# A change to a kernel

A Trainium2 kernel in raw Bass for eight cores. Each change is traced through the code before it is run; then its result is given, and at the end why.

## The inputs

From the reference program:

~~~python
kernel_name = 'mk_recurrent_d1_jaxref_4096_6a0637'
def setup_inputs(seed: int = 0):
    np.random.seed(seed)
    _w = jnp.asarray
    def _L0_attn_setup():
        import math
        import jax, jax.numpy as jnp
        import numpy as np
        B, T, E = (2, 2048, 4096)
        H, HKV = (32, 8)
        DH = E // H
        G = H // HKV
        ROPE_THETA = 500000.0
        ROPE_FACTOR = 32.0
        HI_FREQ_FACTOR = 4.0
        LO_FREQ_FACTOR = 1.0
        ORIG_CTX = 8192
        def _rope_cos_sin(t_len):
            inv_freq = 1.0 / ROPE_THETA ** (jnp.arange(0, DH, 2, dtype=jnp.float32) / DH)
            wavelen = 2.0 * math.pi / inv_freq
            cut_lo = ORIG_CTX / HI_FREQ_FACTOR
            cut_hi = ORIG_CTX / LO_FREQ_FACTOR
            inv_freq = jnp.where(wavelen > cut_hi, inv_freq / ROPE_FACTOR, inv_freq)
            smooth = (ORIG_CTX / wavelen - LO_FREQ_FACTOR) / (HI_FREQ_FACTOR - LO_FREQ_FACTOR)
            smoothed = (1.0 - smooth) * inv_freq / ROPE_FACTOR + smooth * inv_freq
            is_medium = ~(wavelen < cut_hi) & ~(wavelen > cut_lo)
            inv_freq = jnp.where(is_medium, smoothed, inv_freq)
            pos = jnp.arange(t_len, dtype=jnp.float32)
            freqs = pos[:, None] * inv_freq[None, :]
            emb = jnp.concatenate([freqs, freqs], axis=-1)
            return (jnp.cos(emb), jnp.sin(emb))
        def _rotate_half(x):
            x1, x2 = jnp.split(x, 2, axis=-1)
            return jnp.concatenate([-x2, x1], axis=-1)
        key = jax.random.key(seed)
        kx, kq, kk, kv, ko = jax.random.split(key, 5)
        w = lambda k, shape: jax.random.normal(k, shape, jnp.float32) * 0.02
        return {'x': jax.random.normal(kx, (B, T, E), jnp.float32), 'Wq': w(kq, (E, E)), 'Wk': w(kk, (HKV * DH, E)), 'Wv': w(kv, (HKV * DH, E)), 'Wo': w(ko, (E, E))}
    _L0_attn_in = _L0_attn_setup()
    def _L0_ffn_setup():
        import jax, jax.numpy as jnp
        import numpy as np
        ALPHA = 32
        R = 16
        SCALING = ALPHA / R
        key = jax.random.key(seed)
        k1, k2, k3, k4 = jax.random.split(key, 4)
        B_, S, D = (4, 2048, 4096)
        H, r, O = (8, R, 4096)
        x = jax.random.normal(k1, (B_, S, D), dtype=jnp.float32)
        A = jax.random.normal(k2, (H, r, D), dtype=jnp.float32) * 0.02
        Bm = jax.random.normal(k3, (H, O, r), dtype=jnp.float32) * 0.02
        Wr = jax.random.normal(k4, (H, D), dtype=jnp.float32) * 0.02
        br = jnp.zeros((H,), dtype=jnp.float32)
        return {'x': x, 'A': A, 'B': Bm, 'Wr': Wr, 'br': br}
    _L0_ffn_in = _L0_ffn_setup()
    _d = {
        "L0_attn_x": _L0_attn_in["x"],
        "L0_attn_Wq": _L0_attn_in["Wq"],
        "L0_attn_Wk": _L0_attn_in["Wk"],
        "L0_attn_Wv": _L0_attn_in["Wv"],
        "L0_attn_Wo": _L0_attn_in["Wo"],
        "L0_ffn_A": _L0_ffn_in["A"],
        "L0_ffn_B": _L0_ffn_in["B"],
        "L0_ffn_Wr": _L0_ffn_in["Wr"],
        "L0_ffn_br": _L0_ffn_in["br"],
    }
    _x0 = _d["L0_attn_x"]
    _d["L0_attn_x"] = jax.random.normal(jax.random.fold_in(jax.random.key(seed), 1), (8, 2048, 4096), dtype=_x0.dtype)
    del _x0
    return _d
~~~

## The kernel

This version passes the check below. Parts that the changes do not touch are left out, as marked.

~~~python
import math
import numpy as np
from contextlib import ExitStack
import concourse.bass as bass
import concourse.mybir as mybir
from concourse.bass_utils import run_bass_kernel_spmd
F32 = mybir.dt.float32
BF16 = mybir.dt.bfloat16
AF = mybir.ActivationFunctionType
ALU = mybir.AluOpType
AX = mybir.AxisListType
CSHIFT = 12.0
ISQ = 1.0 / math.sqrt(128.0)
LN_EPS = 1e-5
T, E, HKV, GQ = 2048, 4096, 8, 4
NEC = E // 128
TBL = T // 128
TCH = T // 512
NJ = T // 128
NS = HKV * GQ
LAG = 2
NXS = 8
AWN = 136
NVB = 6
WV_BEFORE = [0, 0, 2, 4, 6, 7, 8] + [8] * (TBL - 6)
UNITS = [("v", 0, tb) for tb in range(TBL)]
# ... lines 27 to 30 left out
N_DENSE = 1
UNITS += [("q", 1, tc) for tc in range(TCH)]
HEAD_UNITS = {0: list(range(U_Q1 + N_DENSE, U_Q1 + TCH))}
# ... lines 34 to 41 left out
NU = len(UNITS)
VST, ROPED, _r, _v = {}, {}, 0, [0, 0]
for _u, (_k, _, _) in enumerate(UNITS):
    if _k == "v":
        _v[_u % 2] += 1
    else:
        _r += 1
    VST[_u], ROPED[_u] = _v[_u % 2], _r
SLICES = [("k", 0), ("q", 0), ("a", 0), ("q", 1)]
for _hg in range(2, NS):
    if _hg % GQ == 0:
        SLICES.append(("k", _hg // GQ))
    SLICES.append(("q", _hg))
SLICES += [("o", eb) for eb in range(NEC)]
SIDX = {s: i for i, s in enumerate(SLICES)}
UEND = {}
# ... lines 58 to 60 left out
def sl_pieces(s):
    return [(s[0], s[1], q) for q in range(5 if s[0] == "a" else 4)]
PIECES = sl_pieces(("k", 0)) + sl_pieces(("q", 0))
PIECES += [("cos", 0, 0), ("cos", 0, 1), ("sin", 0, 0), ("sin", 0, 1)]
PIECES += [("v", 1, q) for q in range(16)]
PIECES += sl_pieces(("a", 0)) + sl_pieces(("q", 1))
N_A = len(PIECES)
HEAD_CASTS = {}
for _hg in range(NS):
# ... lines 70 to 72 left out
    elif _hg % GQ == GQ - 1:
        _i = SIDX[("q", _hg + 1)]
        _p = sl_pieces(SLICES[_i]) + sl_pieces(SLICES[_i + 1])
        _at = (2, 5, 7, 10, 13, 17, 19, 22)
    else:
        _i = SIDX[("q", _hg + 1)]
        _p = sl_pieces(SLICES[_i + 1])
        _at = (5, 10, 13, 19)
        if _hg == NS - 2:
            _at = (5, 10, 14, 19)
        if _hg == NS - 3:
            _p = [_p[0], ("b", 0, 0), _p[1], ("b", 0, 1), _p[2], _p[3]]
            _at = (2, 5, 10, 13, 17, 20)
    for _a, _x in zip(_at, _p):
        HEAD_CASTS[(_hg, _a)] = len(PIECES)
        PIECES.append(_x)
N_H = len(PIECES)
PIECES += [("b", 0, 2), ("b", 0, 3)]
N_B = len(PIECES)
for _eb in range(2, NEC):
    PIECES += sl_pieces(("o", _eb))
PIDX = {p: i for i, p in enumerate(PIECES)}
def p_slot(p):
    if p < N_A:
        return p % 2
    if p < N_H:
        return 0
    return p - N_H if p < N_B else PIECES[p][2]
P_SEQ, P_PREV, _cnt, _last = [], [], [0, 0, 0, 0], [None] * 4
for _p in range(len(PIECES)):
    _s = p_slot(_p)
    _cnt[_s] += 1
    P_SEQ.append(_cnt[_s])
    P_PREV.append(_last[_s])
    _last[_s] = _p
TILES = []
for _hg in range(NS):
    TILES += [(_hg, "A", 0, 0), (_hg, "B", 0, 0)]
    if _hg:
        TILES += [(_hg - 1, "D", 3, 0)]
    for _tq in range(1, 4):
        TILES += [(_hg, "A", _tq, 0), (_hg, "B", _tq, 0), (_hg, "F", _tq, 0), (_hg, "D", _tq - 1, 0)]
        TILES += [(_hg, "F", _tq, f) for f in range(1, 2 * _tq)]
TILES += [(NS - 1, "D", 3, 0)]
NT = len(TILES)
PR, MK, LASTP, D_AT = [], [], {}, {}
_pr = _mk = 0
for _n, (_hg, _kd, _tq, _f) in enumerate(TILES):
    PR.append(_pr)
    if _kd == "D":
        D_AT[4 * _hg + _tq] = _n
    else:
        _pr += 1
        _mk += _kd in "AB"
        LASTP[4 * _hg + _tq] = _n
    MK.append(_mk)
LAST_OF = {n: ck for ck, n in LASTP.items()}
H_FIRST = {}
# ... lines 131 to 134 left out
def place(n):
    hg = max(h for h in range(NS) if H_FIRST[h] <= n)
    return hg, n - H_FIRST[hg]
PLACE = [place(n) for n in range(NT)]
EXPR = {"A": (128, 1024), "B": (256, 640), "F": (0, 1024)}
def parts(kd, tq, f):
    if kd == "A":
        return [(4 * tq, 512, 512, 0), (4 * tq + 1, 128, 384, 128)]
    if kd == "B":
        return [(4 * tq + 2, 256, 256, 256), (4 * tq + 3, 512, 128, 384)]
    return [(2 * f, 0, 512, 0), (2 * f + 1, 512, 512, 0)]
FILL, U_SLOT = [], {}
for _hg in range(NS):
    _mm = [(u, c) for u in HEAD_UNITS[_hg] for c in range(NEC)]
    _n = 24 if _hg else 23
    for _i in range(_n):
        _a, _b = len(_mm) * _i // _n, len(_mm) * (_i + 1) // _n
# ... lines 152 to 155 left out
U_AT = {}
for _u, _n in U_SLOT.items():
    U_AT[_n] = _u
OUNITS = [(eb, tc) for eb in range(NEC) for tc in range(TCH)]
NO = len(OUNITS)
O_END = {eb: TCH * (eb + 1) for eb in range(NEC)}
NOF = 2
NCB = (NS - 2) // 5
CTX_TILES = ((6, 8, 10, 12, 14, 16), (17, 19, 21, 23, 25, 27), (29, 31, 33, 35, 37, 39), (41, 42, 43, 44, 45, 46))
CTX_AT = {}
# ... lines 166 to 169 left out
OFILL = [[] for _ in range(NT + LAG)]
_mm = [(u, c) for u in range(NOF) for c in range(NS - 2)]
for _i in range(20):
    OFILL[H_FIRST[NS - 1] + 3 + _i] = _mm[46 * _i // 20:46 * (_i + 1) // 20]
OFILL[NT - 2] = OFILL[NT - 2] + _mm[46:]
def build_nc():
# ... lines 176 to 188 left out
    identf = dtt("identf", [128, 128], F32, kind="ExternalInput").ap()
    cmaskf = dtt("cmaskf", [128, 256], F32, kind="ExternalInput").ap()
    vscr = dtt("vscr", [HKV, 128, T], BF16, kind="Internal").ap()
    lowd = dtt("lowd", [128, T], BF16, kind="Internal").ap()
    ctxs = dtt("ctxs", [TCH, 128, NS * 512], BF16, kind="Internal").ap()
    outT = dtt("outT", [E, T], F32, kind="ExternalOutput").ap()
    with ExitStack() as ctx:
        BASE = (nc.sbuf_base + 31) // 32 * 32
        ST = BASE + 131072
        R = ST + 8192
        CN = R + 71680
        def at(name, off, cols, dt):
            return nc.alloc_sbuf_tensor_at(name, [128, cols], dt, offset=off)
        def sem(name):
            return ctx.enter_context(nc.semaphore(name))
        big = at("big", BASE, NEC * T, BF16)
        wvst = at("wvst", BASE + 65536, 16384, F32)
        st = [at("st0", ST, 1024, F32), at("st1", ST + 4096, 1024, F32),
              at("st2", R + 25088, 1024, F32), at("st3", R + 29184, 1024, F32)]
        xs = [at("xs%d" % i, o, 1024, F32) for i, o in enumerate(
            (ST, ST + 4096, R + 59904, R + 64000, R, R + 4096, R + 8192, R + 12288))]
        xn = [at("xn%d" % i, R + 16896 + 2048 * i, 1024, BF16) for i in range(4)]
        wv = at("wv", R + 25088, 16384, BF16)
        cstage = at("cstage", R + 8192, 384, F32)
        kb = [at("kb0", R, T, BF16), at("kb1", R + 25088, T, BF16)]
        qb = [at("qb0", R + 4096, T, BF16), at("qb1", R + 29184, T, BF16)]
        wb = [at("wb0", R + 59904, NEC * AWN, BF16), at("wb1", R + 8192, NEC * AWN, BF16)]
        cosb = at("cosb", R + 16896, T, BF16)
        sinb = at("sinb", R + 20992, T, BF16)
        vb = [at("vb0", R + 33280, T, BF16), at("vb1", R + 37376, T, BF16)]
        pT = [at("pT%d" % i, R + 41472 + 2048 * i, 1024, BF16) for i in range(4)]
        sacc = [at("sacc0", R + 49664, 1024, F32), at("sacc1", ST + 4096, 1024, F32)]
        hi = at("hi", R + 53760, 512, BF16)
        lo = at("lo", R + 54784, 512, BF16)
        rd = at("rd", R + 55808, 512, F32)
        ev = [at("ev%d" % i, R + 57856 + 1024 * i, 512, BF16) for i in range(2)]
        evs = at("evs", R + 68608, 512, BF16)
# ... lines 226 to 229 left out
        bcb = [at("bcb0", R, 2048, BF16), at("bcb1", R + 16896, 2048, BF16)]
        xr = [at("xr%d" % i, R + (4096, 6144, 20992, 23040)[i], 512, F32) for i in range(4)]
        gs = [at("gs%d" % i, R + 41472 + 2048 * i, 512, F32) for i in range(4)]
        ob = [at("ob%d" % i, R + 49664 + 2048 * i, 512, F32) for i in range(4)]
        idb = at("idb", CN, 128, BF16)
        cm2 = at("cm2", CN + 256, 256, BF16)
# ... lines 236 to 243 left out
        C_EPS, C_SH, C_MV, C_LN, C_RS, C_NM = 0, 1, 2, 6, 8, 10
        S = [ctx.enter_context(nc.psum_tensor("S%d" % i, [128, 1024], F32)) for i in range(2)]
        P = [ctx.enter_context(nc.psum_tensor("P%d" % i, [128, 512], F32)) for i in range(2)]
        C = [ctx.enter_context(nc.psum_tensor("C%d" % i, [128, 512], F32)) for i in range(2)]
        Cb = [c.bitcast(BF16) for c in C]
        def sbank(k):
            return S[k // 2][:, (k % 2) * 512:(k % 2) * 512 + 512]
        def vbank(u):
            return sbank(u - 2) if 2 <= u < NVB else P[u % 2][:, :]
        def obank(u):
            return P[u % 6][:, :] if u % 6 < 2 else sbank(u % 6 - 2)
        c_ld, c_cast = sem("c_ld"), sem("c_cast")
        x_ld = [sem("x_ld%d" % i) for i in range(NXS)]
        st_d, mv_d = sem("st_d"), sem("mv_d")
        ln_d, rs_d, nm_d = sem("ln_d"), sem("rs_d"), sem("nm_d")
        nv, na = sem("nv"), sem("na")
        tr_mm, tr_ev = sem("tr_mm"), sem("tr_ev")
        wv_ld = [sem("wv_ld%d" % i) for i in range(8)]
        wv_c = sem("wv_c")
        w_ld = [sem("w_ld%d" % i) for i in range(4)]
        w_cast = sem("w_cast")
        pj_mm, pj_ev = sem("pj_mm"), sem("pj_ev")
        v_st = [sem("v_st0"), sem("v_st1")]
        v_ld = [sem("v_ld0"), sem("v_ld1")]
        sw_ld = sem("sw_ld")
        rope_m, rope_d = sem("rope_m"), sem("rope_d")
        aw_mm = sem("aw_mm")
        rt_lg, rt_mx, rt_ex = sem("rt_lg"), sem("rt_mx"), sem("rt_ex")
        rt_rc, rt_sc, lb_d = sem("rt_rc"), sem("rt_sc"), sem("lb_d")
        lt_mm, lt_ev = sem("lt_mm"), sem("lt_ev")
        lw_st, lw_ld = sem("lw_st"), sem("lw_ld")
        sc_mm, act_d, mk_d = sem("sc_mm"), sem("act_d"), sem("mk_d")
        pv_mm = sem("pv_mm")
        sum_d, cb_d, h_d, hl_d = sem("sum_d"), sem("cb_d"), sem("h_d"), sem("hl_d")
        rd_d, cx_d = sem("rd_d"), sem("cx_d")
        ct_st = [sem("ct_st0"), sem("ct_st1")]
        b_ld = [sem("b_ld%d" % i) for i in range(TCH)]
        g_mm, g_act = sem("g_mm"), sem("g_act")
        o_mm, o_mul, o_add = sem("o_mm"), sem("o_mul"), sem("o_add")
        xr_ld = [sem("xr_ld%d" % i) for i in range(4)]
        o_st = [sem("o_st%d" % i) for i in range(4)]
        def bigb(tb, c):
            o = (tb // 4) * NEC * 512 + c * 512 + (tb % 4) * 128
            return big[:, o:o + 128]
        def bigc(tc, c):
            o = tc * NEC * 512 + c * 512
            return big[:, o:o + 512]
        def pwidth(kind, q):
            return 256 if kind == "a" and q == 4 else 1024
        def psrc(p):
            kind, n, q = PIECES[p]
            cs = slice(q * 1024, q * 1024 + pwidth(kind, q))
            if kind == "a":
                return awr[:, cs]
            if kind == "b":
                return bcat[:, cs]
            if kind == "cos":
                return cosf[:, cs]
            if kind == "sin":
                return sinf[:, cs]
            return {"k": wk4, "q": wq4, "v": wv4, "o": wo4}[kind][n, :, cs]
        def pdst(p):
            kind, n, q = PIECES[p]
            cs = slice(q * 1024, q * 1024 + pwidth(kind, q))
            if kind == "v":
                return wv[:, cs]
            if kind == "b":
                return bcb[q // 2][:, q % 2 * 1024:q % 2 * 1024 + 1024]
            if kind == "cos":
                return cosb[:, cs]
            if kind == "sin":
                return sinb[:, cs]
            return wb[SIDX[(kind, n)] % 2][:, cs]
        blk = ctx.enter_context(nc.Block("main"))
        @blk.sync
        def _(sp):
            def load_x(xq):
                tb, qq = xq // 4, xq % 4
                if xq >= NXS:
                    otb, oqq = (xq - NXS) // 4, (xq - NXS) % 4
                    if oqq < 3:
                        sp.wait_ge(nv, 3 * otb + oqq + 1)
                    else:
                        sp.wait_ge(na, otb + 1)
                if xq == 6:
                    sp.wait_ge(c_cast, 2)
                sp.dma_start(out=xs[xq % NXS][:, :],
                             in_=x_tok[tb * 128:(tb + 1) * 128, qq * 1024:(qq + 1) * 1024]
                             ).then_inc(x_ld[xq % NXS], 16)
            def swap(u):
                sp.wait_ge(pj_ev, u + 1)
                if ROPED[u] > 1:
                    sp.wait_ge(rope_d, ROPED[u] - 1)
                sp.dma_start(out=evs[0:64, :], in_=ev[u % 2][64:128, :]).then_inc(sw_ld, 16)
                sp.dma_start(out=evs[64:128, :], in_=ev[u % 2][0:64, :]).then_inc(sw_ld, 16)
            def load_piece(p):
                s = p_slot(p)
                w = pwidth(PIECES[p][0], PIECES[p][2])
                if P_PREV[p] is not None:
                    sp.wait_ge(w_cast, P_PREV[p] + 1)
                sp.dma_start(out=st[s][:, 0:w], in_=psrc(p)).then_inc(w_ld[s], 16)
            sp.dma_start(out=cstage[:, 0:128], in_=identf[:, :]).then_inc(c_ld, 16)
            sp.dma_start(out=cstage[:, 128:384], in_=cmaskf[:, :]).then_inc(c_ld, 16)
            sp.dma_start(out=brr[:, :], in_=brh[:, :]).then_inc(c_ld, 16)
            def load_wv(i):
                sp.dma_start(out=wvst[:, i * 2048:(i + 1) * 2048],
                             in_=wv4[0, :, i * 2048:(i + 1) * 2048]).then_inc(wv_ld[i], 16)
            for tb in range(TBL):
                for qq in range(4):
                    load_x(4 * tb + qq)
                for i in range(WV_BEFORE[tb], WV_BEFORE[tb + 1]):
                    load_wv(i)
            sp.wait_ge(nv, 3 * 14 + 2)
            for p in range(N_A):
                load_piece(p)
            sp.wait_ge(pj_mm, U_V1 + TBL)
            sp.wait_ge(v_st[0], 16 * VST[U_V0 + 14])
# ... lines 361 to 395 left out
            def load_xr(u):
                eb, tc = OUNITS[u]
                if u >= 4:
                    sp.wait_ge(o_add, u - 3)
                sp.dma_start(out=xr[u % 4][:, :], in_=xT[eb * 128:(eb + 1) * 128, tc * 512:(tc + 1) * 512]
                             ).then_inc(xr_ld[u % 4], 16)
            def store_out(u):
                eb, tc = OUNITS[u]
                sp.wait_ge(o_add, u + 1)
                sp.dma_start(out=outT[eb * 128:(eb + 1) * 128, tc * 512:(tc + 1) * 512], in_=ob[u % 4][:, :]
                             ).then_inc(o_st[u % 4], 16)
            sp.wait_ge(rope_d, ROPED[NU - 1])
            sp.wait_ge(sc_mm, NT)
            for u in range(3):
                load_xr(u)
            load_piece(N_H)
            sp.wait_ge(hl_d, 4 * NS)
            load_piece(N_H + 1)
            for p in range(N_B, N_B + 4):
                load_piece(p)
            for u in range(NO):
                if u:
                    store_out(u - 1)
                if u + 3 < NO:
                    load_xr(u + 3)
                if u >= 4:
                    p = N_B + u
                    if p < len(PIECES):
                        load_piece(p)
            store_out(NO - 1)
            for s in range(4):
                sp.wait_ge(o_st[s], 16 * (NO // 4))
        @blk.tensor
        def _(pe):
            def transposes(tb, qq):
                k = 4 * tb + qq
                if qq < 3:
                    pe.wait_ge(nv, 3 * tb + qq + 1)
                else:
                    pe.wait_ge(na, tb + 1)
                if k >= 2:
                    pe.wait_ge(tr_ev, k - 1)
                for cc in range(8):
                    mm = pe.transpose(Cb[k % 2][:, cc * 128:(cc + 1) * 128],
                                      xn[qq][:, cc * 128:(cc + 1) * 128], idb[:])
                mm.then_inc(tr_mm)
            def v_piece(tb, i):
                u = U_V0 + tb
                if i % 2 == 0:
                    pe.wait_ge(tr_ev, 4 * tb + i // 2 + 1)
                pe.wait_ge(wv_c, i + 1)
                for c in range(4 * i, 4 * i + 4):
                    mm = pe.matmul(vbank(u), bigb(tb, c), wv[:, c * 512:(c + 1) * 512],
                                   start=(c == 0), stop=(c == NEC - 1))
                if i == 7:
                    mm.then_inc(pj_mm)
            def v_part(u, qq):
                _, half, tb = UNITS[u]
                if qq == 0:
                    pe.wait_ge(pj_ev, u - NVB + 1 if u < NVB + 2 else u - 1)
                for c in range(8 * qq, 8 * qq + 8):
                    if half == 1 and tb == 0 and c % 2 == 0:
                        pe.wait_ge(w_cast, PIDX[("v", 1, c // 2)] + 1)
                    mm = pe.matmul(P[u % 2][:, :], bigb(tb, c), wv[:, c * 512:(c + 1) * 512],
                                   start=(c == 0), stop=(c == NEC - 1))
                if qq == 3:
                    mm.then_inc(pj_mm)
            def qk_mm(u, c):
                kind, n, tc = UNITS[u]
                i = SIDX[(kind, n)]
                if c == 0:
                    pe.wait_ge(pj_ev, u - 1)
                if tc == 0 and c % 8 == 0:
                    pe.wait_ge(w_cast, PIDX[(kind, n, c // 8)] + 1)
                mm = pe.matmul(P[u % 2][:, :], wb[i % 2][:, c * 128:(c + 1) * 128], bigc(tc, c),
                               start=(c == 0), stop=(c == NEC - 1))
                if c == NEC - 1:
                    mm.then_inc(pj_mm)
            pe.wait_ge(c_cast, 2)
            for qq in range(4):
# ... lines 476 to 506 left out
            def low_t(tb):
                pe.wait_ge(lb_d, tb + 1)
                if tb >= 2:
                    pe.wait_ge(lt_ev, tb - 1)
                pe.transpose(Cb[tb % 2][:, 0:128], lowb[tb % 4][:, :], idb[:]).then_inc(lt_mm)
            for tb in range(TBL):
                if tb >= 4:
                    pe.wait_ge(lb_d, tb - 3)
                for c in range(NEC):
                    if tb == 0:
                        pe.wait_ge(w_cast, PIDX[("a", 0, (c * AWN + AWN - 1) // 1024)] + 1)
                    mm = pe.matmul(sbank(tb % 4)[:, 0:AWN], bigb(tb, c), wb[0][:, c * AWN:(c + 1) * AWN],
                                   start=(c == 0), stop=(c == NEC - 1))
                mm.then_inc(aw_mm)
                if tb >= 3:
                    low_t(tb - 3)
# ... lines 523 to 527 left out
            def o_part(u, c):
                eb, tc = OUNITS[u]
                if c == 0:
                    if u < NOF:
                        pe.wait_ge(pj_ev, NU - 1 + u)
                    elif u < 6:
                        pe.wait_ge(act_d, NT)
                    else:
                        pe.wait_ge(o_mul, u - 5)
                if tc == 0 and c % 8 == 0:
                    pe.wait_ge(w_cast, PIDX[("o", eb, c // 8)] + 1)
                if eb == 0 and c == 0:
                    pe.wait_ge(b_ld[tc], 16 * NCB)
                if eb == 0 and c >= NS - 2:
                    pe.wait_ge(cx_d, 4 * c + tc + 1)
                mm = pe.matmul(obank(u), wb[SIDX[("o", eb)] % 2][:, c * 128:(c + 1) * 128], bigc(tc, c),
                               start=(c == 0), stop=(c == NEC - 1))
                if c == NEC - 1:
                    mm.then_inc(o_mm)
            def scores(n):
                hg, kd, tq, f = TILES[n]
                h, ck = hg // GQ, 4 * hg + tq
                if n < 2:
                    pe.wait_ge(lb_d, TBL)
                else:
                    pe.wait_ge(act_d, n - 1)
                if kd == "D":
                    pe.wait_ge(hl_d, ck + 1)
                    pe.matmul(S[n % 2][:, 0:512], ones[:], hi[:, :], start=True, stop=False)
                    pe.matmul(S[n % 2][:, 0:512], ones[:], lo[:, :], start=False, stop=True
                              ).then_inc(sc_mm)
                else:
                    if kd == "A":
                        pe.wait_ge(rope_d, ROPED[UEND[("q", hg)] - TCH + tq])
                        pe.wait_ge(rope_d, ROPED[UEND[("k", h)] - TCH + tq])
                    for j, o, w, t0 in parts(kd, tq, f):
                        mm = pe.matmul(S[n % 2][:, o:o + w], kb[h % 2][:, j * 128:(j + 1) * 128],
                                       qb[hg % 2][:, tq * 512 + t0:tq * 512 + t0 + w],
                                       start=True, stop=True)
                    mm.then_inc(sc_mm)
            for n in range(NT + LAG):
                if n < NT - 1:
# ... lines 570 to 576 left out
                if m >= 0 and TILES[m][1] != "D":
                    hg, kd, tq, f = TILES[m]
                    h, ck = hg // GQ, 4 * hg + tq
                    if kd == "A":
                        if ck >= 2:
                            pe.wait_ge(cx_d, ck - 1)
                        else:
                            pe.wait_ge(lt_ev, TBL)
                        if tq == 0 and hg % GQ == 0:
# ... lines 586 to 589 left out
                    for j, o, w, t0 in parts(kd, tq, f):
                        mm = pe.matmul(C[ck % 2][:, t0:t0 + w], vb[h % 2][:, j * 128:(j + 1) * 128],
                                       pT[PR[m] % 4][:, o:o + w], start=(j == 4 * tq),
                                       stop=(m == LASTP[ck] and j == parts(kd, tq, f)[1][0]))
                    mm.then_inc(pv_mm)
                for u, c in fl[len(fl) // 2:]:
                    qk_mm(u, c)
                for u, c in OFILL[n][len(OFILL[n]) // 2:]:
                    o_part(u, c)
            scores(NT - 1)
            def gate(u):
                eb, tc = OUNITS[u]
                if u >= 2:
                    pe.wait_ge(g_act, u - 1)
                else:
                    pe.wait_ge(cx_d, 4 * NS - 1 + u)
                pe.matmul(C[u % 2][:, :], bcb[eb // 16][:, eb % 16 * 128:eb % 16 * 128 + 128],
                          lows[:, tc * 512:(tc + 1) * 512], start=True, stop=True).then_inc(g_mm)
            pe.wait_ge(lw_ld, 16)
            pe.wait_ge(w_cast, PIDX[("b", 0, 1)] + 1)
            gate(0)
            for u in range(NOF):
                for c in range(NS - 2, NEC):
                    o_part(u, c)
            gate(1)
            for u in range(NOF, NO):
                for c in range(NEC):
                    if c == NEC // 2:
                        if u == TCH * 16:
                            pe.wait_ge(w_cast, PIDX[("b", 0, 3)] + 1)
                        gate(u)
                    o_part(u, c)
        @blk.vector
        def _(v):
            def cast_piece(p):
                kind, n, q = PIECES[p]
                s = p_slot(p)
                if p == N_H:
                    v.wait_ge(w_cast, N_H)
                if q == 0 and (kind, n) in SIDX:
                    i = SIDX[(kind, n)]
                    if i <= 1:
                        v.wait_ge(na, TBL)
                    if i >= 2:
                        k2, n2 = SLICES[i - 2]
                        if k2 == "a":
                            v.wait_ge(aw_mm, TBL)
                        elif k2 == "o":
                            v.wait_ge(o_mm, O_END[n2])
                        else:
                            v.wait_ge(pj_mm, UEND[(k2, n2)])
                if kind == "cos" and q == 0:
                    v.wait_ge(tr_mm, 4 * TBL)
                if kind == "v" and q == 0:
                    v.wait_ge(pj_mm, U_V0 + TBL)
                v.wait_ge(w_ld[s], 16 * P_SEQ[p])
                w = pwidth(kind, q)
                v.tensor_copy(pdst(p), st[s][:, 0:w]).then_inc(w_cast)
            def rope(u):
                kind, n, tc = UNITS[u]
                dst = (kb if kind == "k" else qb)[n % 2]
                cs = slice(tc * 512, (tc + 1) * 512)
                v.wait_ge(pj_ev, u + 1)
                v.tensor_tensor(dst[:, cs], ev[u % 2][:, :], cosb[:, cs], ALU.mult)
                v.wait_ge(sw_ld, 32 * ROPED[u])
                v.tensor_tensor(evs[:, :], evs[:, :], sinb[:, cs], ALU.mult).then_inc(rope_m)
                v.wait_ge(rope_m, ROPED[u])
                v.tensor_tensor(dst[:, cs], dst[:, cs], evs[:, :], ALU.add).then_inc(rope_d)
            v.memset(sml[:, C_EPS:C_EPS + 1], LN_EPS)
            v.memset(sml[:, C_SH:C_SH + 1], -CSHIFT)
# ... lines 660 to 663 left out
            def stats(tb, qq):
                xq = 4 * tb + qq
                b = tb % 2
                v.wait_ge(x_ld[xq % NXS], 16 * (xq // NXS + 1))
                for q in range(2):
                    k6 = (qq * 2 + q) * 6
                    bn = v.bn_stats(bst[b][:, k6:k6 + 6], xs[xq % NXS][:, q * 512:(q + 1) * 512])
                if qq == 3:
                    bn.then_inc(st_d)
                    v.wait_ge(st_d, tb + 1)
                    v.bn_aggr(sml[:, C_MV + 2 * b:C_MV + 2 * b + 2], bst[b][:, :]).then_inc(mv_d)
            for qq in range(4):
                stats(0, qq)
            for tb in range(TBL):
# ... lines 678 to 680 left out
                v.scalar_tensor_tensor(sml[:, nm:nm + 1], sml[:, mv:mv + 1], -1.0,
                                       sml[:, rs:rs + 1], ALU.mult, ALU.mult).then_inc(nm_d)
                for qq in range(3):
                    xq = 4 * tb + qq
                    if tb:
                        v.wait_ge(tr_mm, 4 * (tb - 1) + qq + 1)
                    v.tensor_scalar(xn[qq][:, :], xs[xq % NXS][:, :], sml[:, mv:mv + 1],
                                    sml[:, rs:rs + 1], ALU.subtract, ALU.mult).then_inc(nv)
                    if NVB <= tb < TBL - 1:
                        stats(tb + 1, qq)
                if tb + 1 < TBL:
                    for qq in range(0 if tb < NVB else 3, 4):
                        stats(tb + 1, qq)
            for p in range(PIDX[("v", 1, 0)]):
                cast_piece(p)
            v.wait_ge(w_cast, PIDX[("sin", 0, 1)] + 1)
            for k in range(8):
                rope(U_K0 + k)
                cast_piece(PIDX[("v", 1, 2 * k)])
                cast_piece(PIDX[("v", 1, 2 * k + 1)])
            for p in range(PIDX[("a", 0, 0)], N_A):
                cast_piece(p)
            for tb in range(TBL + 1):
                if tb < TBL:
                    b = tb % 2
                    v.wait_ge(aw_mm, tb + 1)
                    v.tensor_tensor(lg[b][:, :], sbank(tb % 4)[:, 128:136], brr[:, :], ALU.add).then_inc(rt_lg)
                    v.wait_ge(rt_lg, tb + 1)
                    v.reduce_max(rtv[:, b:b + 1], lg[b][:, :], axis=AX.X, negate=True).then_inc(rt_mx)
                if tb:
# ... lines 711 to 717 left out
                    v.tensor_scalar(sc8[b][:, :], ex[b][:, :], rtv[:, 4 + b:5 + b], 8.0,
                                    ALU.mult, ALU.mult).then_inc(rt_sc)
                    v.wait_ge(rt_sc, t + 1)
                    if t >= 4:
                        v.wait_ge(lt_mm, t - 3)
                    v.tensor_tensor(lowb[t % 4].rearrange("p (h r) -> p h r", r=16),
                                    sbank(t % 4)[:, 0:128].rearrange("p (h r) -> p h r", r=16),
                                    sc8[b][:, :].unsqueeze(2).broadcast_to([128, 8, 16]), ALU.mult).then_inc(lb_d)
            for u in range(U_Q1, U_Q1 + N_DENSE):
                rope(u)
            for n in range(NT + 1):
                if n and TILES[n - 1][1] == "D":
# ... lines 730 to 733 left out
                    if hg < NS - 2:
                        if ck >= 2:
                            v.wait_ge(ct_st[ck % 2], 16 * (ck // 2))
                        v.tensor_tensor(ctst[ck % 2][:, :], C[ck % 2][:, :], rd[:, :], ALU.mult).then_inc(cx_d)
                    else:
                        v.wait_ge(pj_mm, NU - TCH + tq + 1)
                        v.tensor_tensor(bigc(tq, hg), C[ck % 2][:, :], rd[:, :], ALU.mult).then_inc(cx_d)
                if n < NT and TILES[n][1] != "D":
                    hg, kd, tq, f = TILES[n]
# ... lines 743 to 751 left out
                    elif kd == "B" and tq == 0:
                        v.wait_ge(mk_d, MK[n])
                        v.wait_ge(sum_d, PR[n])
                        v.tensor_tensor(sa[:, 256:512], sa[:, 256:512], p[:, 256:512], ALU.add)
                        v.tensor_tensor(sa[:, 896:1024], sa[:, 896:1024], p[:, 512:640], ALU.add).then_inc(sum_d)
                    elif kd == "F" and f == 0:
                        pa, pb = pT[(PR[n] - 2) % 4], pT[(PR[n] - 1) % 4]
# ... lines 759 to 761 left out
                        v.wait_ge(act_d, n + 1)
                        v.tensor_tensor(sa[:, :], pa[:, :], p[:, :], ALU.add).then_inc(sum_d)
                        v.wait_ge(sum_d, PR[n] - 1)
                        v.tensor_tensor(sa[:, 256:512], sa[:, 256:512], pb[:, 256:512], ALU.add)
                        v.tensor_tensor(sa[:, 896:1024], sa[:, 896:1024], pb[:, 512:640], ALU.add).then_inc(sum_d, 2)
                    elif kd == "F":
                        v.wait_ge(act_d, n + 1)
                        v.wait_ge(sum_d, PR[n])
                        v.tensor_tensor(sa[:, :], sa[:, :], p[:, :], ALU.add).then_inc(sum_d)
                    if n in LAST_OF:
                        v.wait_ge(sum_d, PR[n] + 1)
                        v.tensor_tensor(sa[:, 0:512], sa[:, 0:512], sa[:, 512:1024], ALU.add).then_inc(cb_d)
                        v.wait_ge(cb_d, ck + 1)
                        if ck:
                            v.wait_ge(sc_mm, D_AT[ck - 1] + 1)
                            v.wait_ge(hl_d, ck)
                        v.tensor_copy(hi[:, :], sa[:, 0:512]).then_inc(h_d)
                        v.wait_ge(h_d, ck + 1)
                        v.tensor_tensor(lo[:, :], sa[:, 0:512], hi[:, :], ALU.subtract).then_inc(hl_d)
                if n >= 4 and n - 4 in U_AT:
                    rope(U_AT[n - 4])
            v.wait_ge(hl_d, 4 * NS)
            v.wait_ge(cx_d, 4 * NS)
            for u in range(NO):
                v.wait_ge(o_mm, u + 1)
                v.wait_ge(g_act, u + 1)
                if u >= 4:
                    v.wait_ge(o_st[u % 4], 16 * (u // 4))
                v.tensor_tensor(ob[u % 4][:, :], obank(u), gs[u % 4][:, :], ALU.mult).then_inc(o_mul)
                if u == 1:
                    for p in range(N_H, N_B):
                        cast_piece(p)
                if u >= 3:
                    p = N_B + (u - 3)
                    if p < len(PIECES):
                        cast_piece(p)
        @blk.scalar
        def _(a):
            a.preload_act_table_set("natural_log_exp_and_others")
            def evac(u):
                if u >= 2:
                    if UNITS[u - 2][0] == "v":
                        a.wait_ge(v_st[u % 2], 16 * VST[u - 2])
                    else:
                        a.wait_ge(rope_d, ROPED[u - 2])
                a.wait_ge(pj_mm, u + 1)
                a.copy(ev[u % 2][:, :], vbank(u)).then_inc(pj_ev)
            def store_v(u):
                _, half, tb = UNITS[u]
                a.wait_ge(pj_ev, u + 1)
                a.dma_start(out=vscr[4 * half:4 * half + 4, :, tb * 128:(tb + 1) * 128].rearrange("h p d -> p h d"),
                            in_=ev[u % 2].rearrange("p (h d) -> p h d", d=128)).then_inc(v_st[u % 2], 16)
            def norm_scale(tb):
                b = tb % 2
                a.wait_ge(mv_d, tb + 1)
                a.activation(sml[:, C_LN + b:C_LN + b + 1], sml[:, C_MV + 2 * b + 1:C_MV + 2 * b + 2], AF.Ln,
                             bias=sml[:, C_EPS:C_EPS + 1], scale=1.0).then_inc(ln_d)
                a.wait_ge(ln_d, tb + 1)
                a.activation(sml[:, C_RS + b:C_RS + b + 1], sml[:, C_LN + b:C_LN + b + 1], AF.Exp,
                             bias=0.0, scale=-0.5).then_inc(rs_d)
            def norm_quarter(tb):
                b = tb % 2
                a.wait_ge(nm_d, tb + 1)
                if tb:
                    a.wait_ge(tr_mm, 4 * tb)
                a.activation(xn[3][:, :], xs[(4 * tb + 3) % NXS][:, :], AF.Identity,
                             bias=sml[:, C_NM + b:C_NM + b + 1], scale=sml[:, C_RS + b:C_RS + b + 1]).then_inc(na)
# ... lines 829 to 862 left out
            def low_evac(tb):
                a.wait_ge(lt_mm, tb + 1)
                a.copy(lowt[:, tb * 128:(tb + 1) * 128], Cb[tb % 2][:, 0:128]).then_inc(lt_ev)
# ... lines 866 to 878 left out
            for n in range(NT + 1):
                if n < NT:
# ... lines 881 to 883 left out
                    if kd == "D":
# ... lines 885 to 888 left out
                        a.activation(rd[:, :], rd[:, :], AF.Exp, bias=0.0, scale=-1.0).then_inc(rd_d)
                    else:
                        if PR[n] >= 4:
                            a.wait_ge(pv_mm, PR[n] - 3)
# ... lines 893 to 910 left out
            a.preload_act_table_set("silu_and_others")
            for u in range(NO):
                a.wait_ge(g_mm, u + 1)
                if u >= 4:
                    a.wait_ge(o_mul, u - 3)
                a.activation(gs[u % 4][:, :], C[u % 2][:, :], AF.Silu, bias=0.0, scale=2.0).then_inc(g_act)
        @blk.gpsimd
        def _(g_):
            for i in range(8):
                g_.wait_ge(wv_ld[i], 16)
                g_.tensor_copy(wv[:, i * 2048:(i + 1) * 2048], wvst[:, i * 2048:(i + 1) * 2048]).then_inc(wv_c)
            def cast_piece(p):
                kind, n, q = PIECES[p]
                if p == N_A:
                    g_.wait_ge(w_cast, N_A)
                if q == 0 and (kind, n) in SIDX:
                    k2, n2 = SLICES[SIDX[(kind, n)] - 2]
                    if k2 == "a":
                        g_.wait_ge(aw_mm, TBL)
                    else:
                        g_.wait_ge(pj_mm, UEND[(k2, n2)])
                g_.wait_ge(w_ld[0], 16 * P_SEQ[p])
                g_.tensor_copy(pdst(p), st[0][:, :]).then_inc(w_cast)
            for n in range(NT):
                hg, kd, tq, f = TILES[n]
                if kd in "AB":
                    p = pT[PR[n] % 4]
                    o, s = (128, 384) if kd == "A" else (256, 256)
                    g_.wait_ge(act_d, n + 1)
                    d = p[:, o:o + 2 * s].rearrange("p (k t) -> p k t", t=s)[:, :, 0:128]
                    mk = g_.tensor_tensor(d, d, cm2.rearrange("p (k t) -> p k t", t=128), ALU.mult)
                    if kd == "A" and tq:
                        mk = g_.memset(p[:, 0:128], 0.0)
                    mk.then_inc(mk_d)
                if PLACE[n] in HEAD_CASTS:
                    g_.wait_ge(act_d, n + 1)
                    cast_piece(HEAD_CASTS[PLACE[n]])
            for u in range(NO):
                g_.wait_ge(o_mul, u + 1)
                g_.wait_ge(xr_ld[u % 4], 16 * (u // 4 + 1))
                g_.tensor_add(ob[u % 4][:, :], ob[u % 4][:, :], xr[u % 4][:, :]).then_inc(o_add)
    return nc
def _rope_tables(T):
    DH, theta, factor, hi_f, lo_f, orig = 128, 500000.0, 32.0, 4.0, 1.0, 8192
    i = np.arange(0, DH, 2, dtype=np.float64)
    inv = 1.0 / theta ** (i / DH)
    wav = 2.0 * math.pi / inv
    cut_lo, cut_hi = orig / hi_f, orig / lo_f
    inv = np.where(wav > cut_hi, inv / factor, inv)
    smooth = (orig / wav - lo_f) / (hi_f - lo_f)
    smoothed = (1.0 - smooth) * inv / factor + smooth * inv
    is_med = ~(wav < cut_hi) & ~(wav > cut_lo)
    inv = np.where(is_med, smoothed, inv)
    pos = np.arange(T, dtype=np.float64)
    fr = pos[:, None] * inv[None, :]
    emb = np.concatenate([fr, fr], axis=1).T
    sin = np.sin(emb)
    sin[0:64] = -sin[0:64]
    return [np.ascontiguousarray(np.cos(emb).astype(np.float32)),
            np.ascontiguousarray(sin.astype(np.float32))]
def _tiles(w, n):
    return np.ascontiguousarray(w.reshape(n, 128, NEC, 128).transpose(0, 3, 2, 1).reshape(n, 128, E))
def make_inputs(x, Wq, Wk, Wv, Wo, A, B, Wr, br):
# ... lines 974 to 976 left out
    shared = dict(
# ... lines 978 to 987 left out
        cmaskf=np.ascontiguousarray(np.tile(
            (np.arange(128)[:, None] <= np.arange(128)[None, :]).astype(f), (1, 2))),
    )
    in_maps = []
# ... lines 992 to 997 left out
def kernel(L0_attn_x, L0_attn_Wq, L0_attn_Wk, L0_attn_Wv, L0_attn_Wo,
           L0_ffn_A, L0_ffn_B, L0_ffn_Wr, L0_ffn_br):
    x = np.asarray(L0_attn_x, np.float32)
    in_maps = make_inputs(x, L0_attn_Wq, L0_attn_Wk, L0_attn_Wv, L0_attn_Wo,
                          L0_ffn_A, L0_ffn_B, L0_ffn_Wr, L0_ffn_br)
    nc = build_nc()
    res = run_bass_kernel_spmd(nc, in_maps, core_ids=list(range(len(in_maps))))
    out = np.stack([np.asarray(r["outT"], np.float32).T for r in res.results])
    return np.ascontiguousarray(out)
~~~

## The check

Each version is built for the chip and then run in the instruction-level simulator with its race detector on. The run must end, and the outputs must be finite and agree with the reference within bounds. A version can fail by a data race, a semaphore race, a deadlock, NaN or inf, wrong values, a read of memory that it has not written, or a refusal by the build. The simulator fills memory that was never written with NaN and refuses most reads of bytes that still belong to an earlier tile. The race detector takes semaphore waits and drains, with what follows from them, as order. Queue order serves between TensorE's matmuls and transposes, except in the row-tile case below; on another engine it does not order a compute instruction's write after an earlier compute instruction's read, whatever the distance. It also counts as data races, when nothing orders them, two engines on one PSUM bank and 32-partition quadrant, reads included; two matmuls from different row tiles of one tiling mode into one bank and quadrant; and two Pool instructions in which different Q7 cores both read or both write the same 16 partitions, the cores being counted from each operand's start partition. A wait on an engine's compute instruction covers its earlier compute instructions. Most reads of SBUF or PSUM bytes last written under another tensor's name are refused, padding included.

## Change 1, to the kernel above

~~~diff
--- before.py
+++ after.py
@@ -93,12 +93,14 @@
     PIECES += sl_pieces(("o", _eb))
 PIDX = {p: i for i, p in enumerate(PIECES)}
 def p_slot(p):
+    if p < PIDX[("v", 1, 0)]:
+        return (0, 1, 4, 5)[p % 4]
     if p < N_A:
         return p % 2
     if p < N_H:
         return 0
     return p - N_H if p < N_B else PIECES[p][2]
-P_SEQ, P_PREV, _cnt, _last = [], [], [0, 0, 0, 0], [None] * 4
+P_SEQ, P_PREV, _cnt, _last = [], [], [0] * 6, [None] * 6
 for _p in range(len(PIECES)):
     _s = p_slot(_p)
     _cnt[_s] += 1
@@ -204,7 +206,8 @@
         big = at("big", BASE, NEC * T, BF16)
         wvst = at("wvst", BASE + 65536, 16384, F32)
         st = [at("st0", ST, 1024, F32), at("st1", ST + 4096, 1024, F32),
-              at("st2", R + 25088, 1024, F32), at("st3", R + 29184, 1024, F32)]
+              at("st2", R + 25088, 1024, F32), at("st3", R + 29184, 1024, F32),
+              at("st4", R, 1024, F32), at("st5", R + 4096, 1024, F32)]
         xs = [at("xs%d" % i, o, 1024, F32) for i, o in enumerate(
             (ST, ST + 4096, R + 59904, R + 64000, R, R + 4096, R + 8192, R + 12288))]
         xn = [at("xn%d" % i, R + 16896 + 2048 * i, 1024, BF16) for i in range(4)]
@@ -260,7 +263,7 @@
         tr_mm, tr_ev = sem("tr_mm"), sem("tr_ev")
         wv_ld = [sem("wv_ld%d" % i) for i in range(8)]
         wv_c = sem("wv_c")
-        w_ld = [sem("w_ld%d" % i) for i in range(4)]
+        w_ld = [sem("w_ld%d" % i) for i in range(6)]
         w_cast = sem("w_cast")
         pj_mm, pj_ev = sem("pj_mm"), sem("pj_ev")
         v_st = [sem("v_st0"), sem("v_st1")]
@@ -280,6 +283,7 @@
         b_ld = [sem("b_ld%d" % i) for i in range(TCH)]
         g_mm, g_act = sem("g_mm"), sem("g_act")
         o_mm, o_mul, o_add = sem("o_mm"), sem("o_mul"), sem("o_add")
+        o_addv = sem("o_addv")
         xr_ld = [sem("xr_ld%d" % i) for i in range(4)]
         o_st = [sem("o_st%d" % i) for i in range(4)]
         def bigb(tb, c):
@@ -339,6 +343,8 @@
             def load_piece(p):
                 s = p_slot(p)
                 w = pwidth(PIECES[p][0], PIECES[p][2])
+                if p in (2, 3):
+                    sp.wait_ge(nv, 3 * (TBL - 1) + p - 1)
                 if P_PREV[p] is not None:
                     sp.wait_ge(w_cast, P_PREV[p] + 1)
                 sp.dma_start(out=st[s][:, 0:w], in_=psrc(p)).then_inc(w_ld[s], 16)
@@ -422,9 +428,17 @@
                     p = N_B + u
                     if p < len(PIECES):
                         load_piece(p)
-            store_out(NO - 1)
+            eb, tc = OUNITS[NO - 1]
+            for k in range(2):
+                if k == 0:
+                    sp.wait_ge(o_add, NO)
+                else:
+                    sp.wait_ge(o_addv, 1)
+                cs = slice(tc * 512 + k * 256, tc * 512 + (k + 1) * 256)
+                sp.dma_start(out=outT[eb * 128:(eb + 1) * 128, cs], in_=ob[(NO - 1) % 4][:, k * 256:(k + 1) * 256]
+                             ).then_inc(o_st[(NO - 1) % 4], 16)
             for s in range(4):
-                sp.wait_ge(o_st[s], 16 * (NO // 4))
+                sp.wait_ge(o_st[s], 16 * (NO // 4 + (s == (NO - 1) % 4)))
         @blk.tensor
         def _(pe):
             def transposes(tb, qq):
@@ -612,13 +626,24 @@
                 for c in range(NS - 2, NEC):
                     o_part(u, c)
             gate(1)
-            for u in range(NOF, NO):
+            for u in range(NOF, NO - 1):
                 for c in range(NEC):
                     if c == NEC // 2:
                         if u == TCH * 16:
                             pe.wait_ge(w_cast, PIDX[("b", 0, 3)] + 1)
                         gate(u)
                     o_part(u, c)
+            u = NO - 1
+            eb, tc = OUNITS[u]
+            gate(u)
+            pe.wait_ge(o_mul, u - 5)
+            for k in range(2):
+                for c in range(NEC):
+                    mm = pe.matmul(obank(u)[:, k * 256:(k + 1) * 256],
+                                   wb[SIDX[("o", eb)] % 2][:, c * 128:(c + 1) * 128],
+                                   bigc(tc, c)[:, k * 256:(k + 1) * 256],
+                                   start=(c == 0), stop=(c == NEC - 1))
+                mm.then_inc(o_mm)
         @blk.vector
         def _(v):
             def cast_piece(p):
@@ -782,7 +807,7 @@
                     rope(U_AT[n - 4])
             v.wait_ge(hl_d, 4 * NS)
             v.wait_ge(cx_d, 4 * NS)
-            for u in range(NO):
+            for u in range(NO - 1):
                 v.wait_ge(o_mm, u + 1)
                 v.wait_ge(g_act, u + 1)
                 if u >= 4:
@@ -795,6 +820,17 @@
                     p = N_B + (u - 3)
                     if p < len(PIECES):
                         cast_piece(p)
+            u = NO - 1
+            v.wait_ge(g_act, NO)
+            v.wait_ge(o_st[u % 4], 16 * (u // 4))
+            for k in range(2):
+                ks = slice(k * 256, (k + 1) * 256)
+                v.wait_ge(o_mm, NO + k)
+                v.tensor_tensor(ob[u % 4][:, ks], obank(u)[:, ks], gs[u % 4][:, ks], ALU.mult).then_inc(o_mul)
+            v.wait_ge(xr_ld[u % 4], 16 * (u // 4 + 1))
+            v.wait_ge(o_mul, NO + 1)
+            v.tensor_tensor(ob[u % 4][:, 256:512], ob[u % 4][:, 256:512], xr[u % 4][:, 256:512], ALU.add
+                            ).then_inc(o_addv)
         @blk.scalar
         def _(a):
             a.preload_act_table_set("natural_log_exp_and_others")
@@ -946,9 +982,10 @@
                     g_.wait_ge(act_d, n + 1)
                     cast_piece(HEAD_CASTS[PLACE[n]])
             for u in range(NO):
+                w = 512 if u < NO - 1 else 256
                 g_.wait_ge(o_mul, u + 1)
                 g_.wait_ge(xr_ld[u % 4], 16 * (u // 4 + 1))
-                g_.tensor_add(ob[u % 4][:, :], ob[u % 4][:, :], xr[u % 4][:, :]).then_inc(o_add)
+                g_.tensor_add(ob[u % 4][:, 0:w], ob[u % 4][:, 0:w], xr[u % 4][:, 0:w]).then_inc(o_add)
     return nc
 def _rope_tables(T):
     DH, theta, factor, hi_f, lo_f, orig = 128, 500000.0, 32.0, 4.0, 1.0, 8192
~~~

### Trace

1. The hunks, in order.
- `p_slot`: pieces 0..11 (k0, q0, cos, sin; `PIDX[("v",1,0)]` = 12) take slots 0,1,4,5 in turn.
- `_cnt`, `_last` grow to 6.
- `st4` at R and `st5` at R+4096, 4096 bytes each; these alias `xs4`/`kb0` and `xs5`/`qb0`.
- `w_ld` grows to 6; new semaphore `o_addv`.
- `load_piece`: pieces 2 and 3 wait on `nv`.
- SP tail: unit 127 is stored in two halves; the final `o_st[3]` target rises by 16.
- PE: unit 127 runs as two 256-column groups in `obank(127)`, each incrementing `o_mm`.
- DVE: unit 127 is multiplied per half, then the second half gets its residual add.
- Pool: the last add covers columns 0:256 only.

2. Slot counts. Slot 0 gets p=0,4,8; slot 1 gets 1,5,9; slot 4 gets 2,6,10; slot 5 gets 3,7,11. From p=12 on, `p % 2` applies, so `P_PREV[12]` = 8 and `P_PREV[13]` = 9. The loader increments `w_ld[s]` and DVE waits on `w_ld[s]` for `16 * P_SEQ[p]`, with both sides taken from `p_slot`. A reload waits on `w_cast >= P_PREV+1`, so each semaphore has one DMA in flight. Pool's casts use slot 0 with the recomputed `P_SEQ`. The counts agree.

3. Can the DMA into `st4`/`st5` overwrite x data still being read? With xq%8, slot 4 is last used by xq=60 (tb 15, qq 0) and slot 5 by xq=61 (tb 15, qq 1). The normalising `tensor_scalar` for (tb, qq) brings `nv` to 3tb+qq+1, which is 46 and 47. The new wait is `3*15 + p - 1`: 46 for p=2 and 47 for p=3. The `bn_stats` reads of those slots are earlier DVE instructions, and the wait covers them. ScalarE reads only slots (4tb+3)%8 = 3 or 7. The DMA writes under the name `st4`, and the cast reads under the same name.

4. Slots 0 and 1 alias `xs0`/`xs1`, last read at xq=56,57 (tb 14), giving `nv` = 43, 44. The line `sp.wait_ge(nv, 3 * 14 + 2)` = 44 covers both.

5. Can rope write `kb0`/`qb0` while `st4`/`st5` are live? The last loads there are p=10 and p=11. Their casts wait on `w_ld[4]`/`w_ld[5]` at 48. Before the first rope stands `v.wait_ge(w_cast, PIDX[("sin",0,1)] + 1)` = 12, so the writes to `kb0` and `qb0` follow the casts' reads by semaphore. No later piece uses slot 4 or 5.

6. Is there a new deadlock in the early phase? SP's waits on `nv` = 46, 47 need of SP only loads already issued above them. The weight casts come after the normalising loop on DVE. No cycle forms.

7. The output bank of the last unit. NO = 32 × 4 = 128 and u = 127. 127 % 6 = 1, so `obank(127)` = `P[1][:, :]`, which is [128, 512] fp32, 2048 bytes per partition. The Trainium skill, "PSUM — Partial Sum Buffer", gives a bank as 2 KiB. Columns 0:256 and 256:512 therefore lie in one bank, across all four quadrants.

8. Are the accumulation flags sound for two groups in one bank? Group k=0 runs c=0..31 to its end before group k=1 begins, and matmuls finish in program order on TensorE. The `start=True` of k=1 clears the written-bits of the bank but leaves the data. Nothing accumulates onto columns 0:256 afterwards, so the values of both halves stay right. The previous user of P1, unit 121, is released by `pe.wait_ge(o_mul, u - 5)` = 122.

9. The gate of unit 127 moves ahead of the matmuls. `gate(127)` waits on `g_act >= 126` and writes `C[1]`, last read by the Silu of unit 125, which is increment 126. ScalarE then waits on `o_mul >= 124` before writing `gs[3]`. The weight waits in `o_part` apply only at tc == 0 and were taken at u = 124. Nothing needed is lost by bypassing `o_part`.

10. Does DVE touch P1 while PE still writes it? `o_mm` reaches 127 after unit 126, 128 after group k=0, and 129 after group k=1.
- DVE k=0: `v.wait_ge(o_mm, NO + 0)` = 128, then `tensor_tensor` reads `obank(u)[:, 0:256]`.
- PE after the increment to 128: it goes straight on to 32 matmuls into `obank(u)[:, 256:512]`. No `pe.wait_ge` stands inside the `k` loop.
- The DVE read is ordered after group 0. Nothing orders it against group 1: PE does not wait on `o_mul`, and DVE's wait for 129 comes only after this read.
The same skill page says two engines on one bank and quadrant collide even at disjoint columns, and that guarding goes by bank, not by address. The check counts this pairing as a data race. The two accesses are unordered on every schedule.

11. The remaining DVE and Pool accesses to `ob[3]`. `o_st[3] >= 16*31` covers the store of unit 123. `o_mul` goes to 128, then 129. Pool waits on `o_mul >= 128` and `xr_ld[3] >= 512`, then touches columns 0:256 only. DVE waits on `xr_ld[3] >= 512` and on `o_mul >= 129` before adding on 256:512, which orders its own read after its write. The two engines write disjoint SBUF bytes and read disjoint halves of `xr[3]`. All operands of the adds are fp32 SBUF, and the multiply has one PSUM input.

12. The casts dropped from DVE's loop. At u = 127, p = N_B + 124 exceeds `len(PIECES)` = N_B + 120, so no cast went missing.

13. The final stores. SP's loop still stores units 0..126. The halves wait on `o_add >= 128` and `o_addv >= 1`. `o_st[3]` receives 31 stores (u = 3, 7, ..., 123) plus 2, which is 33 × 16, matching `16 * (32 + 1)`. The two halves share `o_st[3]`, but the only later wait is for the full total. DVE's wait for 496 precedes both halves through `o_mul` and `o_add`, so their increments cannot meet it.

14. Weighing. The staging-slot change closes at steps 3 and 5, and the semaphore counts of the tail agree. The one fault is the VectorE read of P1 columns 0:256 against the TensorE matmuls into P1 columns 256:512, with no wait between them. It lies at the very end of the run, nothing earlier is found to fail, and it is unordered whatever the timing. The forecast is a data race in the form of a PSUM bank conflict.

Verdict before the run: it fails with a data race (chance of passing: 5 in 100).

### Result

The version failed with a data race.

~~~text
PsumBankConflict: PSUM bank conflict (core 0): DVE READ(P1) and the earlier PE WRITE(P1) both use PSUM bank 5, partitions 0-31, and nothing orders them: the earlier instruction is PE instruction #14245 and engine DVE is only synchronized with PE instructions through #14224.
Prior Instruction I-19781 :  PE Matmult out=[dt.float32@P1_set+256:[[512, 128], [1, 256]]] in=[dt.bfloat16@big_43_set+59648:[[65536, 128], [1, 256]], dt.bfloat16@wb0_69_set+2560:[[4352, 128], [1, 128]]] start_tensor_calc=False stop_tensor_calc=False tile_size=(128, 128) tile_position=(0, 0) 
Current Instruction I-25483 : DVE TensorTensor out=[dt.float32@ob3_108_set:[[512, 128], [1, 256]]] in=[dt.float32@P1_set:[[512, 128], [1, 256]], dt.float32@gs3_104_set:[[512, 128], [1, 256]]] op=AluOpType.mult  update:S[o_mul]++1
~~~

## Trying a fix

Step 10 found this. DVE's read of P1 columns 0:256 is synchronized through PE #14224, the end of group k=0; #14245 is c=20 of group k=1 in bank 5. The second group needs another free bank, which keeps the halves overlapping; a PE wait on o_mul would not.

~~~diff
--- before.py
+++ after.py
@@ -637,8 +637,8 @@
             eb, tc = OUNITS[u]
             gate(u)
-            pe.wait_ge(o_mul, u - 5)
             for k in range(2):
+                pe.wait_ge(o_mul, u + k - 5)
                 for c in range(NEC):
-                    mm = pe.matmul(obank(u)[:, k * 256:(k + 1) * 256],
+                    mm = pe.matmul(obank(u + k)[:, k * 256:(k + 1) * 256],
                                    wb[SIDX[("o", eb)] % 2][:, c * 128:(c + 1) * 128],
                                    bigc(tc, c)[:, k * 256:(k + 1) * 256],
@@ -827,5 +827,5 @@
                 ks = slice(k * 256, (k + 1) * 256)
                 v.wait_ge(o_mm, NO + k)
-                v.tensor_tensor(ob[u % 4][:, ks], obank(u)[:, ks], gs[u % 4][:, ks], ALU.mult).then_inc(o_mul)
+                v.tensor_tensor(ob[u % 4][:, ks], obank(u + k)[:, ks], gs[u % 4][:, ks], ALU.mult).then_inc(o_mul)
             v.wait_ge(xr_ld[u % 4], 16 * (u // 4 + 1))
             v.wait_ge(o_mul, NO + 1)
~~~

Group k=1 moves to obank(128), which is sbank(0) since 128 % 6 = 2. Unit 122 used it last, and its multiply brings o_mul to 123, the new wait for k=1. PE leaves P1 alone after o_mm reaches 128, and DVE reads sbank(0) only at 129. No semaphore total changes and no wait cycle arises. The remaining risk is another fault hidden behind the first, in left-out lines or the early staging slots; steps 3 to 5 speak against it. Chance of passing: 92 in 100.

The patched version passed the check.

The run confirms that the whole patched kernel passes, staging-slot change included; it was not run on a chip. The patch cures the fault: group k=1 writes `sbank(0)` while VectorE reads `P1`, so the two halves may still overlap. No part of the change is given up. The patch adds one wait, for unit 122's multiply, the last read of that bank. The staging-slot hunks were tested only together with the rest.

## Why change 1 failed

The rule comes from the check and from the Trainium skill, "PSUM — Partial Sum Buffer": two engines on one bank and quadrant collide even at disjoint columns. A chip would be harmed too, since the page reports a collision error and wrong data for the reader. The passing kernel was protected by `v.wait_ge(o_mm, u + 1)`, which came after all 32 matmuls of the bank.

The trace in hindsight. Step 10 decided it, resting on step 7's bank arithmetic. Step 6's "No cycle forms" covered printed lines only, with parts of the SP, PE and DVE blocks left out; the run reaching the last unit settles it for the simulator. Step 9 relied on the weight waits taken at u = 124, which are printed in `o_part`. The patched version keeps the staging-slot hunks and the split stores unchanged, so steps 2 to 5, 11 and 13 hold for the simulator. The trace named no second fault, and the patched version showed none.

To carry over. When a matmul output is split by columns so that VectorE or ScalarE can start on the first part early, compute the bank of each part. Parts in one 2 KiB bank and quadrant need a wait between the reader and the later matmuls, or separate banks with the new bank's previous reader waited for.
